# A change to a kernel

A Trainium2 kernel in raw Bass. Each change is traced through the code before it is run; then its result is given, and at the end why.

## The inputs

The reference program's inputs, by name, type and shape:

~~~text
L0_attn_x: float32 [1, 1024, 256]
L0_attn_wq: float32 [256, 2048]
L0_attn_w_down: float32 [256, 128]
L0_attn_w_up: float32 [128, 4096]
L0_attn_wo: float32 [2048, 256]
L0_ffn_router_w: float32 [64, 256]
L0_ffn_w1: float32 [64, 96, 256]
L0_ffn_v1: float32 [64, 96, 256]
L0_ffn_w2: float32 [64, 96, 256]
L0_c: float32 [1, 256]
L0_wmod: float32 [256, 1536]
L1_attn_ln_gamma: float32 [256]
L1_attn_ln_beta: float32 [256]
L1_attn_expand: float32 [1088, 256]
L1_attn_project: float32 [256, 512]
L1_attn_pos_mult: float32 []
L1_ffn_gate_w: float32 [8, 256]
L1_ffn_expert_wg: float32 [8, 352, 256]
L1_ffn_expert_wd: float32 [8, 256, 176]
L1_ffn_shared_wg: float32 [704, 256]
L1_ffn_shared_wd: float32 [256, 352]
L1_c: float32 [1, 256]
L1_wmod: float32 [256, 1536]
~~~

## The kernel

This version passes the check below. Parts that the changes do not touch are left out, as marked.

~~~python
from contextlib import ExitStack
import concourse.bass as bass
from concourse import mybir
F32 = mybir.dt.float32
F32R = mybir.dt.float32r
BF16 = mybir.dt.bfloat16
ALU = mybir.AluOpType
ACT = mybir.ActivationFunctionType
AX = mybir.AxisListType.X
P = 128
T = 1024
NT = T // P
D = 256
KD = D // P
# ... lines 15 to 20 stand in the diff
NSB = SLOTS // P
EPB = P // C0
QK1, EXP1 = D // 8, 2 * D
E1, K1, I1 = 8, 2, 176
SI1 = 2 * I1
def wait_pos(eng, sem, count):
    if not isinstance(count, int) or count > 0:
        eng.wait_ge(sem, count)
def modulation(nc, sb, src, cst, modv, x_res, load_sem):
    with ExitStack() as ctx:
        c_col = ctx.enter_context(nc.sbuf_tensor("c_col", [P, 2, KD], F32))
        s_col = ctx.enter_context(nc.sbuf_tensor("s_col", [P, 2, KD], F32))
        s_wide = ctx.enter_context(nc.sbuf_tensor("s_wide", [P, 2, KD, P], F32))
        wmod = ctx.enter_context(nc.sbuf_tensor("wmod", [P, 2, KD, 6 * D], F32))
        gneg = ctx.enter_context(nc.sbuf_tensor("gneg", [P, 2, 2, D], F32))
        gsign = ctx.enter_context(nc.sbuf_tensor("gsign", [P, 2, 2, D], F32))
        ps = [ctx.enter_context(nc.psum_tensor(f"mod_ps{i}", [P, 512], F32)) for i in range(6)]
        c_loaded, wmod_loaded, const_loaded = (nc.alloc_semaphore(n) for n in ("c_loaded", "wmod_loaded", "const_loaded"))
        silu_done, wide_done, mod_ready, mod_copied, gate_step = (
            nc.alloc_semaphore(n) for n in ("silu_done", "wide_done", "mod_ready", "mod_copied", "gate_step"))
        with nc.Block() as block:
            @block.sync
            def _(sp):
                for l in range(2):
                    sp.dma_start(c_col[:, l, :], src[f"L{l}_c"].rearrange("o (k p) -> p (o k)", p=P),
                                 allow_slow_non_contiguous=True).then_inc(c_loaded, 16)
                for l in range(2):
                    sp.dma_start(wmod[:, l], src[f"L{l}_wmod"].rearrange("(k p) n -> p k n", p=P)).then_inc(wmod_loaded, 16)
                sp.dma_start(x_res[:], src["L0_attn_x"].rearrange("o (n p) d -> p (o n) d", p=P)).then_inc(load_sem, 16)
                for dst, name in cst:
                    sp.dma_start(dst, src[name]).then_inc(const_loaded, 16)
                sp.wait_ge(load_sem, 16)
                sp.wait_ge(const_loaded, 16 * len(cst))
            @block.scalar
            def _(act):
                act.wait_ge(c_loaded, 32)
                act.activation(s_col[:], c_col[:], ACT.Silu).then_inc(silu_done, 1)
            @block.tensor
            def _(pe):
                pe.wait_ge(wmod_loaded, 32)
                pe.wait_ge(wide_done, 4)
                for l in range(2):
                    for n in range(3):
                        for k in range(KD):
                            mm = pe.matmul(ps[3 * l + n][:], s_wide[:, l, k, :], wmod[:, l, k, n * 512:(n + 1) * 512],
                                           start=(k == 0), stop=(k == KD - 1))
                        mm.then_inc(mod_ready, 1)
            @block.vector
            def _(dve):
                dve.wait_ge(silu_done, 1)
                for l in range(2):
                    for k in range(KD):
                        dve.tensor_copy(s_wide[:, l, k, :], s_col[:, l, k:k + 1].to_broadcast([P, P])).then_inc(wide_done, 1)
                for l in range(2):
                    for n in range(3):
                        dve.wait_ge(mod_ready, 3 * l + n + 1)
                        dve.tensor_copy(modv[:, l, n * 512:(n + 1) * 512], ps[3 * l + n][:]).then_inc(mod_copied, 1)
                dve.wait_ge(mod_copied, 6)
                m = modv[:].rearrange("p l (a b d) -> p l a b d", a=2, b=3)
                dve.tensor_scalar(m[:, :, :, 1, :], m[:, :, :, 1, :], 1.0, None, ALU.add).then_inc(gate_step, 1)
                dve.tensor_scalar(gneg[:], m[:, :, :, 2, :], -1.0, 0.25, ALU.mult, ALU.max).then_inc(gate_step, 1)
                dve.tensor_scalar(gsign[:], m[:, :, :, 2, :], 0.0, 2.0, ALU.is_ge, ALU.mult).then_inc(gate_step, 1)
# ... lines 83 to 86 left out
                for l in range(2):
                    dve.scalar_tensor_tensor(m[:, l, :, 2, :], gsign[:, l], -1.0, gneg[:, l], ALU.add, ALU.mult).then_inc(gate_step, 1)
                dve.wait_ge(gate_step, 7)
def norm_tiles(nc, tag, x, scale, shift, h, hT, ident, eps_col):
    with ExitStack() as ctx:
# ... lines 92 to 96 left out
        ps = [ctx.enter_context(nc.psum_tensor(f"{tag}_ps{i}", [P, 512], F32)) for i in range(4)]
# ... lines 98 to 100 left out
        with nc.Block() as block:
            @block.vector
            def _(dve):
                for t in range(NT):
                    dve.bn_stats(stats[:, t, :], x[:, t, :]).then_inc(stats_done, 1)
                for t in range(NT):
                    dve.wait_ge(stats_done, t + 1)
                    dve.bn_aggr(mv[:, t, :], stats[:, t, :]).then_inc(mv_done, 1)
                dve.wait_ge(mv_done, NT)
                for t in range(NT):
                    dve.scalar_tensor_tensor(z[:, t, :], x[:, t, :], mv[:, t, 0:1], scale, ALU.subtract, ALU.mult).then_inc(z_done, 1)
                    if t == 1:
                        dve.wait_ge(std_done, 1)
                        dve.reciprocal(rstd[:], std[:]).then_inc(rstd_done, 1)
                dve.wait_ge(rstd_done, 1)
                for t in range(NT):
                    dve.wait_ge(z_done, t + 1)
                    dve.scalar_tensor_tensor(h[:, t, :], z[:, t, :], rstd[:, t:t + 1], shift, ALU.mult, ALU.add).then_inc(h_done, 1)
            @block.scalar
            def _(act):
                act.wait_ge(mv_done, NT)
                act.activation(std[:], mv[:, :, 1], ACT.Sqrt, bias=eps_col[:]).then_inc(std_done, 1)
                if hT is not None:
                    for t in range(NT):
                        act.wait_ge(turned, t + 1)
                        act.activation(hT[:, :, t * P:(t + 1) * P], ps[t % 4][:, 0:KD * P].rearrange("p (k c) -> p k c", k=KD),
                                       ACT.Copy).then_inc(copied, 1)
            @block.tensor
            def _(pe):
                if hT is not None:
                    for t in range(NT):
                        pe.wait_ge(h_done, t + 1)
                        if t >= 4:
                            pe.wait_ge(copied, t - 3)
                        for k in range(KD):
                            mm = pe.transpose(ps[t % 4][:, k * P:(k + 1) * P], h[:, t, k * P:(k + 1) * P], ident[:])
                        mm.then_inc(turned, 1)
def latent(nc, src, hT, ckvT, w_down):
    with ExitStack() as ctx:
        ps = [ctx.enter_context(nc.psum_tensor(f"lat_ps{i}", [P, 512], F32)) for i in range(2)]
        lat_ready, lat_copied = nc.alloc_semaphore("lat_ready"), nc.alloc_semaphore("lat_copied")
        with nc.Block() as block:
            @block.tensor
            def _(pe):
                for c in range(2):
                    for k in range(KD):
                        mm = pe.matmul(ps[c][:], w_down[:, k, :], hT[:, k, c * 512:(c + 1) * 512], start=(k == 0), stop=(k == KD - 1))
                    mm.then_inc(lat_ready, 1)
            @block.vector
            def _(dve):
                for c in range(2):
                    dve.wait_ge(lat_ready, c + 1)
                    dve.tensor_copy(ckvT[:, c * 512:(c + 1) * 512], ps[c][:]).then_inc(lat_copied, 1)
def attention0(nc, src, hT, ckvT, outT, rope, ident, ident_b, mask_b):
    with ExitStack() as ctx:
        def sb(name, shape, dt=F32):
            return ctx.enter_context(nc.sbuf_tensor(name, shape, dt))
        def ps(name):
            return ctx.enter_context(nc.psum_tensor(name, [P, 512], F32))
        w_q = [sb(f"w_q{b}", [P, KD, DH]) for b in range(2)]
        w_kv = [sb(f"w_kv{b}", [P, 2 * DH]) for b in range(2)]
        qkT = [sb(f"qkT{b}", [P, 2, T]) for b in range(2)]
# ... lines 163 to 169 stand in the diff
        s_ps = [ctx.enter_context(nc.psum_tensor(f"s_ps{b}", [P, 2, 512], F32)) for b in range(2)]
        t_ps, o_ps, pj_ps = [ps("t_ps0"), ps("t_ps1")], ps("o_ps"), ps("pj_ps")
        def sem(n):
            return nc.alloc_semaphore("a0_" + n)
        w_ready = [sem("w_ready0"), sem("w_ready1")]
        proj_done, ab_done, v_done, rope_done, qk_turned, qk_copied = (
            sem(n) for n in ("proj_done", "ab_done", "v_done", "rope_done", "qk_turned", "qk_copied"))
        s_ready, max_done, exp_done, recip_done, norm_done = (
            sem(n) for n in ("s_ready", "max_done", "exp_done", "recip_done", "norm_done"))
        t_ready = [sem("t_ready0"), sem("t_ready1")]
        t_copied = [sem("t_copied0"), sem("t_copied1")]
        pv_done, o_copied, pool_steps = sem("pv_done"), sem("o_copied"), sem("pool_steps")
        wq_d = src["wq_split"].rearrange("(k p) n -> p k n", p=P)
        wkv_d = src["L0_attn_w_up"]
        def scores_view(slot, i):
            w = (i + 1) * P
            if w <= 512:
                return s_ps[slot][:, 0:1, 0:w], [(0, 0, w)]
            return s_ps[slot][:, 0:2, 0:w // 2], [(0, 0, w // 2), (1, w // 2, w)]
        def steps(eng, step):
            for i in range(NT):
                step(0, i, 0)
            with eng.Fori(0, (H - 2) // 2) as pair:
                for u in (1, 2):
                    for i in range(NT):
# ... lines 195 to 201 stand in the diff
                h, i, u = h - 1, i + NT, 1 - u
            if i >= NT:
                h, i, u = h + 1, i - NT, 1 - u
            return h, i, u, h * NT + i
        def real(h):
            return not isinstance(h, int) or 0 <= h < H
        with nc.Block() as block:
            @block.sync
            def _(sp):
                def load(h, b):
                    wait_pos(sp, proj_done, NT * (h - 1))
                    sp.dma_start(w_q[b][:], wq_d[:, :, bass.ds(h * DH, DH)]).then_inc(w_ready[b], 16)
                    sp.dma_start(w_kv[b][:], wkv_d[:, bass.ds(h * 2 * DH, 2 * DH)]).then_inc(w_ready[b], 16)
                load(0, 0)
                load(1, 1)
                with sp.Fori(1, H // 2) as pair:
                    for b in range(2):
                        load(2 * pair + b, b)
# ... lines 220 to 245 stand in the diff
                        _, parts = scores_view(i % 2, i)
                        d0 = i * P
                        for bank, lo, hi in parts:
                            last = hi == (i + 1) * P
                            if last:
                                pe.matmul(s_ps[i % 2][:, bank, d0 - lo:d0 - lo + P], ident_b[:], mask_b[:],
                                          start=True, stop=False, skip_group_check=True)
                            mm = pe.matmul(s_ps[i % 2][:, bank, 0:hi - lo], qkT[u][:, 0, i * P:(i + 1) * P],
                                           qkT[u][:, 1, lo:hi], start=not last, stop=True, skip_group_check=True)
                        mm.then_inc(s_ready, 1)
                    if real(hp):
                        pe.wait_ge(norm_done, g - 1)
# ... lines 258 to 268 stand in the diff
                        pe.wait_ge(t_copied[0], g - 1)
# ... lines 270 to 282 stand in the diff
            def _(dve):
                def rope_products(i, n, b):
                    dve.wait_ge(proj_done, n + 1)
                    wait_pos(dve, rope_done, n - 1)
                    x = pj_ps[:, 0:2 * DH].rearrange("p (a d) -> p a d", a=2)
                    half = DH // 2
                    dve.tensor_tensor(rope_a[b][:], x, rope[:, 0, i], ALU.mult)
                    dve.tensor_tensor(rope_b[b][:, :, 0:half], x[:, :, half:DH], rope[:, 1, i, :, 0:half], ALU.mult)
                    dve.tensor_tensor(rope_b[b][:, :, half:DH], x[:, :, 0:half], rope[:, 1, i, :, half:DH],
                                      ALU.mult).then_inc(ab_done, 1)
# ... lines 293 to 299 stand in the diff
                                          negate=True).then_inc(max_done, 1)
                    if real(hp):
                        dve.wait_ge(t_ready[0], g - 1)
                        wait_pos(dve, pv_done, g - 3)
                        w = min(tp + 1, 4)
                        dve.tensor_copy(probsT[tp % 2][:, 0:w, :], t_ps[0][:, 0:w * P].rearrange("p (a c) -> p a c", a=w))\
# ... lines 306 to 317 stand in the diff
            @block.scalar
# ... lines 319 to 325 stand in the diff
                    act.activation(v_sb[u][:, i, :], pj_ps[:, 2 * DH:3 * DH], ACT.Copy).then_inc(v_done, 1)
# ... lines 327 to 336 stand in the diff
                        out = probs[i % 4][:, 0:(i + 1) * P].rearrange("p (a c) -> p a c", a=len(parts))
                        act.activation(out, view, ACT.Exp, bias=nmax[:, i % 4:i % 4 + 1],
                                       accum_out=rowsum[:, i % 4:i % 4 + 1]).then_inc(exp_done, 1)
                    if real(hp) and tp >= 4:
                        act.wait_ge(t_ready[1], hp * 4 + tp - 3)
                        wait_pos(act, pv_done, g - 3)
# ... lines 343 to 373 stand in the diff
        wo = ctx.enter_context(nc.sbuf_tensor("wo", [P, H, D], F32))
        part = [ctx.enter_context(nc.sbuf_tensor(f"wo_part{i}", [P, D], F32)) for i in range(2)]
        ps = [ctx.enter_context(nc.psum_tensor(f"wo_ps{i}", [P, 512], F32)) for i in range(2)]
        wo_loaded, y_ready, gated, added = (nc.alloc_semaphore(n) for n in ("wo_loaded", "wo_ready", "wo_gated", "wo_added"))
        with nc.Block() as block:
            @block.sync
            def _(sp):
                sp.dma_start(wo[:], src["L0_attn_wo"].rearrange("(h p) d -> p h d", p=P)).then_inc(wo_loaded, 16)
            @block.tensor
            def _(pe):
                pe.wait_ge(wo_loaded, 16)
                for t in range(NT):
                    if t >= 2:
                        pe.wait_ge(gated, t - 1)
                    for h in range(H):
                        mm = pe.matmul(ps[t % 2][:, 0:D], outT[:, h, t * P:(t + 1) * P], wo[:, h, :], start=(h == 0), stop=(h == H - 1))
                    mm.then_inc(y_ready, 1)
            @block.vector
            def _(dve):
                for t in range(NT):
                    dve.wait_ge(y_ready, t + 1)
                    dve.tensor_tensor(part[t % 2][:], ps[t % 2][:, 0:D], gate, ALU.mult).then_inc(gated, 1)
                    dve.wait_ge(gated, t + 1)
                    dve.tensor_tensor(x_res[:, t, :], x_res[:, t, :], part[t % 2][:], ALU.add).then_inc(added, 1)
def route0(nc, src, h, hT, hw_hi, hw_lo, onehot, posT, ident):
    with ExitStack() as ctx:
        def sb(name, shape, dt=F32):
            return ctx.enter_context(nc.sbuf_tensor(name, shape, dt))
        def sem(n):
            return nc.alloc_semaphore("r0_" + n)
        rw = sb("rw", [P, KD, E0])
        ones_b, before_b = sb("ones_b", [P, P], BF16), sb("before_b", [P, P], BF16)
        slot_c = sb("slot_c", [P, C0])
        nmax, total, inv = sb("r_nmax", [P, NT]), sb("r_total", [P, NT]), sb("r_inv", [P, NT])
        shifted, ex, marked = sb("r_shifted", [P, NT, E0]), sb("r_ex", [P, NT, E0]), sb("r_marked", [P, NT, E0])
        top = sb("r_top", [P, NT, K0])
        chosen, chosen_b = sb("r_chosen", [P, NT, E0]), sb("r_chosen_b", [P, NT, E0], BF16)
        off, place = sb("r_off", [P, NT, E0]), sb("r_place", [P, NT, E0])
        wts = sb("r_wts", [P, NT, E0])
        ps = [ctx.enter_context(nc.psum_tensor(f"r_ps{i}", [P, 512], F32)) for i in range(4)]
        loaded, logits_ready, shifted_done, exp_done, step_done, chosen_done, pos_ready, place_done, turned, split_hi = (
            sem(n) for n in ("loaded", "logits_ready", "shifted_done", "exp_done", "step_done", "chosen_done", "pos_ready",
                             "place_done", "turned", "split_hi"))
        logits = ps[0][:].rearrange("p (n e) -> p n e", n=NT)
        pos = ps[1][:].rearrange("p (n e) -> p n e", n=NT)
        with nc.Block() as block:
            @block.sync
            def _(sp):
                sp.dma_start(rw[:], src["router_t"]).then_inc(loaded, 16)
                sp.dma_start(ones_b[:], src["ones_b"]).then_inc(loaded, 16)
                sp.dma_start(before_b[:], src["before_b"]).then_inc(loaded, 16)
                sp.dma_start(slot_c[:], src["slot_c"]).then_inc(loaded, 16)
            @block.tensor
            def _(pe):
                pe.wait_ge(loaded, 64)
                for n in range(NT):
                    for k in range(KD):
# ... lines 431 to 439 left out
                for n in range(NT):
                    mm = pe.transpose(ps[2 + n // 4][0:E0, (n % 4) * P:(n % 4 + 1) * P], place[:, n, :], ident[:])
# ... lines 442 to 444 left out
            def _(act):
                act.wait_ge(shifted_done, 1)
                act.activation(ex[:], shifted[:], ACT.Exp).then_inc(exp_done, 1)
# ... lines 448 to 454 left out
            def _(dve):
# ... lines 456 to 462 left out
                dve.tensor_tensor(shifted[:], logits, nmax[:].unsqueeze(2).to_broadcast([P, NT, E0]), ALU.add).then_inc(shifted_done, 1)
                dve.wait_ge(exp_done, 1)
# ... lines 465 to 472 left out
                after(dve.tensor_tensor(wts[:], ex[:], chosen[:], ALU.mult))
                after(dve.tensor_reduce(total[:], wts[:], AX, ALU.add))
                after(dve.reciprocal(inv[:], total[:]))
                after(dve.tensor_tensor(wts[:], wts[:], inv[:].unsqueeze(2).to_broadcast([P, NT, E0]), ALU.mult))
                after(dve.tensor_scalar(off[:], chosen[:], -100.0, 100.0, ALU.mult, ALU.add))
                dve.wait_ge(pos_ready, 1)
                after(dve.tensor_tensor(off[:], off[:], pos, ALU.add))
                after(dve.tensor_scalar(place[:], off[:], 200.0, None, ALU.min))
                dve.sem_inc(place_done, 1)
# ... lines 482 to 492 left out
def gather0(nc, src, hw_hi, hw_lo, onehot, xgT, wg):
    with ExitStack() as ctx:
        own = ctx.enter_context(nc.sbuf_tensor("own_b", [P, SLOTS], BF16))
        ps = [ctx.enter_context(nc.psum_tensor(f"g_ps{i}", [P, 512], F32)) for i in range(4)]
        own_loaded, g_ready, g_copied = (nc.alloc_semaphore(n) for n in ("own_loaded", "g_ready", "g_copied"))
        groups = [(s, k) for s in range(SLOTS // 512) for k in range(KD + 1)]
        with nc.Block() as block:
# ... lines 500 to 513 left out
            def _(dve):
                dve.wait_ge(own_loaded, 16)
                for q, (s, k) in enumerate(groups):
# ... lines 517 to 520 left out
                    else:
                        dve.tensor_tensor(wg[:, cols], ps[q % 4][:], own[:, cols], ALU.mult).then_inc(g_copied, 1)
def experts0(nc, src, xgT, wg, posT, gate, x_res):
    with ExitStack() as ctx:
        def sb(name, shape, dt=F32):
            return ctx.enter_context(nc.sbuf_tensor(name, shape, dt))
# ... lines 527 to 555 left out
        def real(b):
            return not isinstance(b, int) or 0 <= b < NSB
        with nc.Block() as block:
# ... lines 559 to 573 left out
            def _(pe):
# ... lines 575 to 578 left out
                def step(b, u):
                    if real(b):
# ... lines 581 to 592 left out
                    if real(b - 1):
# ... lines 594 to 599 left out
                    if real(b - 2):
# ... lines 601 to 612 left out
            def _(act):
                def step(b, u):
                    if real(b):
# ... lines 616 to 618 left out
                    if real(b - 1):
# ... lines 620 to 624 left out
            def _(dve):
                def step(b, u):
                    if real(b):
                        dve.wait_ge(sil_done, b + 1)
                        dve.tensor_tensor(act_v[u % 2][:], sil[u % 2][:], up_ps[0:F0, P:2 * P], ALU.mult).then_inc(act_v_done, 1)
                        dve.wait_ge(act_v_done, b + 1)
                        wait_pos(dve, y_ready, b - 1)
                        dve.tensor_tensor(act_w[u % 2][:], act_v[u % 2][:], up_ps[0:F0, 2 * P:3 * P], ALU.mult).then_inc(act_done, 1)
# ... lines 633 to 637 left out
                    if real(b - 1):
# ... lines 639 to 643 left out
                for t in range(NT):
                    dve.tensor_tensor(part[t % 2][:], sum_ps[:, t // 2, t % 2, :], gate, ALU.mult).then_inc(gated, 1)
                    dve.wait_ge(gated, t + 1)
                    dve.tensor_tensor(x_res[:, t, :], x_res[:, t, :], part[t % 2][:], ALU.add).then_inc(added, 1)
def project1(nc, src, hT, qT, kT, value, catT, bias, mask_b):
    LOC, VAL, PRE = 2 * QK1, 2 * QK1 + EXP1 - D, EXP1
    with ExitStack() as ctx:
        def sb(name, shape, dt=F32):
            return ctx.enter_context(nc.sbuf_tensor(name, shape, dt))
# ... lines 653 to 658 left out
        ps = [ctx.enter_context(nc.psum_tensor(f"p1_ps{i}", [P, 512], F32)) for i in range(8)]
        w_loaded, pos_loaded, pos_abs, pos_ln, pos_step = (sem(n) for n in ("w_loaded", "pos_loaded", "pos_abs", "pos_ln", "pos_step"))
        qk_ready, qk_copied, v_ready, v_gate, v_done, l_ready, l_gate, l_done = (
            sem(n) for n in ("qk_ready", "qk_copied", "v_ready", "v_gate", "v_done", "l_ready", "l_gate", "l_done"))
        with nc.Block() as block:
# ... lines 664 to 669 left out
            def _(pe):
# ... lines 671 to 679 left out
                for t in range(NT):
                    if t >= 2:
                        pe.wait_ge(v_done, t - 1)
# ... lines 683 to 686 left out
                for q in range(4):
                    c, half = q // 2, q % 2
                    pe.wait_ge(qk_copied, 4)
# ... lines 690 to 696 left out
            def _(act):
# ... lines 698 to 701 left out
                for t in range(NT):
                    act.wait_ge(v_ready, t + 1)
                    if t >= 2:
                        act.wait_ge(v_done, t - 1)
# ... lines 706 to 712 left out
            def _(dve):
                dve.wait_ge(pos_loaded, 32)
                dve.scalar_tensor_tensor(pos_e[:, 0:1], pm[:], -1.0, pm[:], ALU.mult, ALU.min).then_inc(pos_abs, 1)
# ... lines 716 to 718 left out
                dve.tensor_tensor(pos_s[:, 1:2], pos_s[:, 0:1], pos_l[:], ALU.add).then_inc(pos_step, 1)
                for j in range(2):
                    for c in range(2):
                        dve.wait_ge(qk_ready, 2 * j + c + 1)
                        dve.tensor_scalar((kT if j else qT)[:, c * 512:(c + 1) * 512], ps[2 * j + c][0:QK1, :],
                                          1.0 if j else QK1 ** -0.5, None, ALU.mult).then_inc(qk_copied, 1)
                dve.wait_ge(pos_step, 2)
                dve.tensor_scalar(bias[:], bias[:], pos_s[:, 1:2], None, ALU.mult).then_inc(pos_step, 1)
                dve.wait_ge(pos_step, 3)
                dve.tensor_tensor(bias[:, T - P:T], bias[:, T - P:T], mask_b[:], ALU.add).then_inc(pos_step, 1)
                for t in range(NT):
                    dve.wait_ge(v_gate, t + 1)
                    dve.tensor_tensor(value[:, t, :], gate_v[t % 2][:], ps[4 + t % 2][:, 0:D], ALU.mult).then_inc(v_done, 1)
                for q in range(4):
                    c, half = q // 2, q % 2
                    dve.wait_ge(l_gate, q + 1)
                    dve.tensor_tensor(catT[:, c, half * 512:(half + 1) * 512], gate_l[q % 2][:], ps[2 * (q % 2)][:],
                                      ALU.mult).then_inc(l_done, 1)
def attend1(nc, src, qT, kT, value, catT, bias, hm, gate, x_res, ident):
    with ExitStack() as ctx:
        def sb(name, shape, dt=F32):
            return ctx.enter_context(nc.sbuf_tensor(name, shape, dt))
# ... lines 741 to 744 left out
        probs = [sb(f"probs1_{i}", [P, T]) for i in range(3)]
        probsT = [sb(f"probs1T{i}", [P, NT, P]) for i in range(2)]
        nmax, rowsum, rinv = sb("nmax1", [P, NT]), sb("rowsum1", [P, NT]), sb("rinv1", [P, NT])
        part = [sb(f"part1_{i}", [P, 2, D]) for i in range(2)]
        s_ps = [ctx.enter_context(nc.psum_tensor(f"s1_ps{b}", [P, 2, 512], F32)) for b in range(2)]
        t_ps = [ctx.enter_context(nc.psum_tensor(f"t1_ps{b}", [P, 512], F32)) for b in range(2)]
        o_ps = ctx.enter_context(nc.psum_tensor("o1_ps", [P, 512], F32))
        y_ps = ctx.enter_context(nc.psum_tensor("y1_ps", [P, 512], F32))
        w_loaded, s_ready, biased, max_done, exp_done, recip_done, norm_done, pv_done, o_copied, y_ready, y_step, added = (
            sem(n) for n in ("w_loaded", "s_ready", "biased", "max_done", "exp_done", "recip_done", "norm_done", "pv_done",
                             "o_copied", "y_ready", "y_step", "added"))
# ... lines 756 to 762 left out
        with nc.Block() as block:
# ... lines 764 to 767 left out
            def _(pe):
                for i in range(NT + 3):
# ... lines 770 to 776 left out
                    if 0 <= p < NT:
                        pe.wait_ge(norm_done, p + 1)
                        for j in range(p // 4 + 1):
                            wait_pos(pe, t_copied[j], p if j == 0 else p - 4)
                            for kb in range(4 * j, min(4 * j + 4, p + 1)):
                                mm = pe.transpose(t_ps[j][:, (kb % 4) * P:(kb % 4 + 1) * P], probs[p % 3][:, kb * P:(kb + 1) * P], ident[:])
                            mm.then_inc(t_ready[j], 1)
                    y = i - 3
                    if 0 <= y < NT:
                        pe.wait_ge(w_loaded, 16)
                        pe.wait_ge(o_copied, y + 1)
# ... lines 788 to 791 left out
                    if 0 <= p < NT:
# ... lines 793 to 795 left out
                        wait_pos(pe, o_copied, p)
                        for v in range(2):
                            for kb in range(p + 1):
                                mm = pe.matmul(o_ps[:, v * P:(v + 1) * P], value[:, kb, v * P:(v + 1) * P], probsT[p % 2][:, kb, :],
                                               start=(kb == 0), stop=(kb == p))
                        mm.then_inc(pv_done, 1)
            @block.vector
            def _(dve):
                for i in range(NT + 3):
                    if i < NT:
                        dve.wait_ge(s_ready, i + 1)
                        wait_pos(dve, exp_done, i - 1)
                        off = (NT - 1 - i) * P
                        dve.tensor_tensor(halves(s_sb[i % 2][:, 0:(i + 1) * P], i), view(i % 2, i),
                                          halves(bias[:, off:off + (i + 1) * P], i), ALU.add).then_inc(biased, 1)
# ... lines 811 to 813 left out
                    if 0 <= p < NT:
                        dve.wait_ge(t_ready[0], p + 1)
                        wait_pos(dve, pv_done, p - 1)
# ... lines 817 to 819 left out
                    if i < NT:
                        dve.wait_ge(exp_done, i + 1)
                        dve.reciprocal(rinv[:, i:i + 1], rowsum[:, i:i + 1]).then_inc(recip_done, 1)
                    y = i - 3
                    if 0 <= y < NT:
                        dve.wait_ge(y_ready, y + 1)
                        dve.tensor_tensor(part[y % 2][:, 0, :], y_ps[:, 0:D], hm[:, y, :], ALU.add).then_inc(y_step, 1)
                        dve.wait_ge(y_step, 2 * y + 1)
                        dve.tensor_tensor(part[y % 2][:, 1, :], part[y % 2][:, 0, :], gate, ALU.mult).then_inc(y_step, 1)
                        dve.wait_ge(y_step, 2 * y + 2)
                        dve.tensor_tensor(x_res[:, y, :], x_res[:, y, :], part[y % 2][:, 1, :], ALU.add).then_inc(added, 1)
                    if 0 <= p < NT:
                        dve.wait_ge(pv_done, p + 1)
                        dve.tensor_copy(catT[:, 2:4, p * P:(p + 1) * P], o_ps[:, 0:2 * P].rearrange("p (a c) -> p a c", a=2))\
                           .then_inc(o_copied, 1)
            @block.scalar
            def _(act):
                for i in range(NT + 2):
                    if i < NT:
                        act.wait_ge(max_done, i + 1)
                        act.activation(probs[i % 3][:, 0:(i + 1) * P], s_sb[i % 2][:, 0:(i + 1) * P], ACT.Exp, bias=nmax[:, i:i + 1],
                                       accum_out=rowsum[:, i:i + 1]).then_inc(exp_done, 1)
                    p = i - 2
                    if p >= 4:
                        act.wait_ge(t_ready[1], p - 3)
                        wait_pos(act, pv_done, p - 1)
# ... lines 846 to 849 left out
            def _(pool):
                for i in range(NT):
                    pool.wait_ge(recip_done, i + 1)
                    p = probs[i % 3][:, 0:(i + 1) * P]
                    pool.tensor_scalar(p, p, rinv[:, i:i + 1], 1.0, ALU.mult, ALU.mult).then_inc(norm_done, 1)
NE1 = E1 + 2
HI1 = I1 // 2
def route1(nc, src, hT, comb, h_hi, h_lo):
    with ExitStack() as ctx:
        def sb(name, shape, dt=F32):
            return ctx.enter_context(nc.sbuf_tensor(name, shape, dt))
# ... lines 861 to 866 left out
        ps = ctx.enter_context(nc.psum_tensor("r1_ps", [P, 512], F32))
        loaded, logits_ready, shifted_done, exp_done, step_done, split_done = (
            nc.alloc_semaphore("r1_" + n) for n in ("loaded", "logits_ready", "shifted_done", "exp_done", "step_done", "split_done"))
# ... lines 870 to 872 left out
        with nc.Block() as block:
# ... lines 874 to 884 left out
            def _(act):
                act.activation(h_hi[:], hT[:], ACT.Copy).then_inc(split_done, 1)
                act.wait_ge(shifted_done, 1)
                act.activation(prob[:], shifted[:], ACT.Exp).then_inc(exp_done, 1)
            @block.vector
            def _(dve):
# ... lines 891 to 899 left out
                dve.tensor_tensor(shifted[:], logits, wide(nmax[:]), ALU.add).then_inc(shifted_done, 1)
                dve.wait_ge(exp_done, 1)
                after(dve.tensor_reduce(total[:], prob[:], AX, ALU.add))
                after(dve.reciprocal(inv[:], total[:]))
                after(dve.tensor_tensor(prob[:], prob[:], wide(inv[:]), ALU.mult))
# ... lines 905 to 910 left out
                dve.tensor_reduce(above_n[:], above[:], AX, ALU.add)
                for n in range(NT):
                    ins = dve.tensor_tensor_scan(rank[:, n, :], one_t[:], equal[:, n, :], 0.0, ALU.mult, ALU.add)
                after(ins)
                after(dve.tensor_tensor(rank[:], rank[:], wide(above_n[:]), ALU.add))
                after(dve.scalar_tensor_tensor(ok[:], rank[:], float(K1), equal[:], ALU.is_le, ALU.mult))
                after(dve.tensor_tensor(ok[:], ok[:], above[:], ALU.add))
                after(dve.tensor_tensor(wts[:], prob[:], ok[:], ALU.mult))
                after(dve.tensor_reduce(wsum[:], wts[:], AX, ALU.add))
                after(dve.tensor_scalar(wsum[:], wsum[:], 1e-20, None, ALU.add))
                after(dve.reciprocal(inv[:], wsum[:]))
                after(dve.tensor_tensor(comb[:, :, 0:E1], wts[:], wide(inv[:]), ALU.mult))
                dve.wait_ge(split_done, 1)
                after(dve.tensor_tensor(h_lo[:], hT[:], h_hi[:], ALU.subtract))
def experts1(nc, src, h_hi, h_lo, comb, gate, x_res):
    with ExitStack() as ctx:
        def sb(name, shape, dt=F32):
            return ctx.enter_context(nc.sbuf_tensor(name, shape, dt))
# ... lines 929 to 943 left out
        acc_zero, pool_steps = sem("acc_zero"), sem("pool_steps")
# ... lines 945 to 952 left out
        def real(e):
            return not isinstance(e, int) or 0 <= e < NE1
        with nc.Block() as block:
# ... lines 956 to 967 left out
            def _(pool):
                def step(e, b):
                    if not real(e):
# ... lines 971 to 973 left out
                    pool.sem_inc(pool_steps, 1)
# ... lines 975 to 981 left out
            def _(pe):
                def step(e, b):
                    if real(e):
# ... lines 985 to 994 left out
                    if real(e - 1):
# ... lines 996 to 1006 left out
            def _(act):
                def step(e, b):
                    if not real(e):
# ... lines 1010 to 1022 left out
            def _(dve):
                def step(e, b):
                    if real(e):
                        for q in range(5):
                            if q < 4:
                                dve.wait_ge(sil_done, 4 * e + q + 1)
                                wait_pos(dve, lo_done, 4 * e + q - 1)
                                dve.tensor_tensor(prod[q % 2][:], sil[q % 2][:], up_ps[q % 2][0:HI1, 1, :], ALU.mult).then_inc(prod_done, 1)
# ... lines 1031 to 1036 left out
                    if real(e - 1):
                        for t in range(NT):
# ... lines 1039 to 1041 left out
                            dve.scalar_tensor_tensor(acc[:, t, :], dn_ps[t % 4][:, 0:D], w, acc[:, t, :], ALU.mult, ALU.add).then_inc(summed, 1)
# ... lines 1043 to 1045 left out
                for t in range(NT):
                    dve.wait_ge(summed, NT * (NE1 - 1) + t + 1)
                    dve.tensor_tensor(acc[:, t, :], acc[:, t, :], gate, ALU.mult).then_inc(last_step, 1)
                dve.wait_ge(last_step, NT)
                dve.tensor_tensor(x_res[:], x_res[:], acc[:], ALU.add).then_inc(last_step, 1)
def rest(nc, src, x_res, row, ident, ident_b, mask_b, eps_col, stop):
    with ExitStack() as ctx:
        def sb(name, shape, dt=F32):
            return ctx.enter_context(nc.sbuf_tensor(name, shape, dt))
        posT, xgT, wg = sb("posT", [P, T], BF16), sb("xgT", [P, KD, SLOTS]), sb("wg", [P, SLOTS])
        with ExitStack() as inner:
# ... lines 1057 to 1059 left out
            with ExitStack() as routing:
                h = routing.enter_context(nc.sbuf_tensor("h1", [P, NT, D], F32))
                hT = routing.enter_context(nc.sbuf_tensor("h1T", [P, KD, T], F32))
                norm_tiles(nc, "ln1", x_res, row(0, 4), row(0, 3), h, hT, ident, eps_col)
                route0(nc, src, h, hT, hw_hi, hw_lo, onehot, posT, ident)
# ... lines 1065 to 1068 left out
    with ExitStack() as ctx:
        def sb(name, shape, dt=F32):
            return ctx.enter_context(nc.sbuf_tensor(name, shape, dt))
# ... lines 1072 to 1082 left out
        norm_tiles(nc, "ln2", x_res, row(1, 1), row(1, 0), hm, None, ident, eps_col)
        norm_tiles(nc, "ln3", hm, rows[:, 0, :], rows[:, 1, :], h, hT, ident, eps_col)
        project1(nc, src, hT, qT, kT, value, catT, bias, mask_b)
        attend1(nc, src, qT, kT, value, catT, bias, hm, row(1, 2), x_res, ident)
    if stop < 4:
        return
    with ExitStack() as ctx:
        def sb(name, shape, dt=F32):
            return ctx.enter_context(nc.sbuf_tensor(name, shape, dt))
        h_hi, h_lo, comb = sb("h3_hi", [P, KD, T], F32R), sb("h3_lo", [P, KD, T], F32R), sb("comb", [P, NT, NE1])
        with nc.sbuf_tensor("h3", [P, NT, D], F32) as h, nc.sbuf_tensor("h3T", [P, KD, T], F32) as hT:
            norm_tiles(nc, "ln4", x_res, row(1, 4), row(1, 3), h, hT, ident, eps_col)
# ... lines 1095 to 1103 left out
def build(nc, src, out, stop=99):
    with ExitStack() as ctx:
        def sb(name, shape, dt=F32):
            return ctx.enter_context(nc.sbuf_tensor(name, shape, dt))
        x_res = sb("x_res", [P, NT, D])
        modv = sb("modv", [P, 2, 6 * D])
        ident, ident_b = sb("ident", [P, P]), sb("ident_b", [P, P], BF16)
# ... lines 1111 to 1115 left out
        consts = [(ident[:], "ident"), (ident_b[:], "ident_b"), (mask_b[:], "mask_b"), (eps_col[:], "eps")]
        with ExitStack() as inner:
            outT = inner.enter_context(nc.sbuf_tensor("outT", [P, H, T], F32))
            with ExitStack() as first:
                rope = first.enter_context(nc.sbuf_tensor("rope", [P, 2, NT, 2, DH], F32))
# ... lines 1121 to 1123 left out
                with nc.sbuf_tensor("h0", [P, NT, D], F32) as h:
                    norm_tiles(nc, "ln0", x_res, row(0, 1), row(0, 0), h, hT, ident, eps_col)
                ckvT = first.enter_context(nc.sbuf_tensor("ckvT", [P, T], F32))
                latent(nc, src, hT, ckvT, w_down)
                attention0(nc, src, hT, ckvT, outT, rope, ident, ident_b, mask_b)
            output0(nc, src, outT, row(0, 2), x_res)
        if stop > 1:
            rest(nc, src, x_res, row, ident, ident_b, mask_b, eps_col, stop)
        store(nc, x_res, out)
def laid_out(inputs):
# ... lines 1134 to 1136 left out
    wq = a["L0_attn_wq"].reshape(D, H, DH // 2, 2).transpose(0, 1, 3, 2).reshape(D, H * DH)
    wup = a["L0_attn_w_up"].reshape(P, H, 2, DH)
    wk = wup[:, :, 0].reshape(P, H, DH // 2, 2).transpose(0, 1, 3, 2).reshape(P, H, 1, DH)
    wup = np.concatenate([wk, wup[:, :, 1:]], axis=2).reshape(P, H * 2 * DH)
    inv_freq = (1.0 / 10000.0 ** (np.arange(0, DH, 2, dtype=f32) / f32(DH))).astype(f32)
# ... lines 1142 to 1144 left out
    table = np.stack([table * f32(DH ** -0.5), table], axis=2)
    table = table.reshape(2, NT, P, 2, DH).transpose(2, 0, 1, 3, 4)
    upper = np.arange(P)[None, :] > np.arange(P)[:, None]
    bf = np.dtype("bfloat16")
    out = {
# ... lines 1150 to 1152 left out
        "rope": table, "ident": np.eye(P, dtype=f32), "ident_b": np.eye(P).astype(bf),
# ... lines 1154 to 1191 left out
~~~

## The check

Each version is built for the chip and then run in the instruction-level simulator with its race detector on. The run must end, and the outputs must be finite and agree with the reference within bounds. A version can fail by a data race, a semaphore race, a deadlock, NaN or inf, wrong values, a read of memory that it has not written, or a refusal by the build. The simulator fills memory that was never written with NaN and refuses most reads of bytes that still belong to an earlier tile.

## Change 1, to the kernel above

~~~diff
--- before.py
+++ after.py
@@ -15,6 +15,7 @@
 H = 16
 DH = 128
 LAG = 6
+QLAG = 2
 EPS = 1e-5
 E0, K0, F0, C0 = 64, 8, 96, 32
 SLOTS = E0 * C0
@@ -163,7 +164,7 @@
         v_sb = [sb(f"v_sb{b}", [P, NT, DH]) for b in range(2)]
         rope_a = [sb(f"rope_a{b}", [P, 2, DH]) for b in range(2)]
         rope_b = [sb(f"rope_b{b}", [P, 2, DH]) for b in range(2)]
-        rope_r = [sb(f"rope_r{b}", [P, 2, DH]) for b in range(2)]
+        rope_r = [sb(f"rope_r{b}", [P, 2, DH]) for b in range(4)]
         probs = [sb(f"probs{b}", [P, T]) for b in range(4)]
         probsT = [sb(f"probsT{b}", [P, NT, P]) for b in range(2)]
         nmax, rowsum, rinv = sb("nmax", [P, 4]), sb("rowsum", [P, 4]), sb("rinv", [P, 4])
@@ -195,7 +196,7 @@
                         step(2 * pair + u, i, u % 2)
             for i in range(NT):
                 step(H - 1, i, (H - 1) % 2)
-            for i in range(2):
+            for i in range(3):
                 step(H, i, H % 2)
         def at(h, i, u):
             if i < 0:
@@ -220,26 +221,24 @@
             @block.tensor
             def _(pe):
                 def project(h, i, u, n):
-                    wait_pos(pe, qk_copied, n)
+                    wait_pos(pe, v_done, n)
                     pe.wait_ge(w_ready[u], 16 * h + 32 - 16 * u)
                     for k in range(KD):
                         pe.matmul(pj_ps[:, 0:DH], hT[:, k, i * P:(i + 1) * P], w_q[u][:, k, :],
                                   start=(k == 0), stop=(k == KD - 1))
                     pe.matmul(pj_ps[:, DH:3 * DH], ckvT[:, i * P:(i + 1) * P], w_kv[u][:],
                               start=False, stop=True, skip_group_check=True).then_inc(proj_done, 1)
-                def turn_qk(n, b):
+                def turn_qk(n, b, g):
                     pe.wait_ge(rope_done, n + 1)
-                    pe.wait_ge(v_done, n + 1)
+                    wait_pos(pe, o_copied, g - 2)
                     for j in range(2):
-                        mm = pe.transpose(pj_ps[:, j * P:(j + 1) * P], rope_r[b][:, j, :], ident[:])
+                        mm = pe.transpose(o_ps[:, (2 + j) * P:(3 + j) * P], rope_r[b][:, j, :], ident[:])
                     mm.then_inc(qk_turned, 1)
                 def step(h, i, u):
                     g = h * NT + i
                     hn, tn, un, n = at(h, i + LAG, u)
                     hp, tp, up, _ = at(h, i - 2, u)
-                    hl = at(h, i + LAG - 1, u)[0]
-                    if real(hl):
-                        turn_qk(n - 1, (i + 1) % 2)
+                    hl = at(h, i + LAG - QLAG, u)[0]
                     if real(h):
                         pe.wait_ge(qk_copied, g + 1)
                         wait_pos(pe, exp_done, g - 1)
@@ -258,11 +257,12 @@
                         for j in range(tp // 4 + 1):
                             before = g - 2 if j == 0 else hp * 4 + tp - 4
                             wait_pos(pe, t_copied[j], before)
-                            blocks = range(4 * j, min(4 * j + 4, tp + 1))
-                            for kb in blocks:
+                            for kb in range(4 * j, min(4 * j + 4, tp + 1)):
                                 mm = pe.transpose(t_ps[j][:, (kb % 4) * P:(kb % 4 + 1) * P],
                                                   probs[tp % 4][:, kb * P:(kb + 1) * P], ident[:])
                             mm.then_inc(t_ready[j], 1)
+                    if real(hl):
+                        turn_qk(n - QLAG, (i + LAG - QLAG) % 4, g)
                     if real(hn):
                         project(hn, tn, un, n)
                     if real(hp):
@@ -270,13 +270,16 @@
                         if tp >= 4:
                             pe.wait_ge(t_copied[1], hp * 4 + tp - 3)
                         wait_pos(pe, o_copied, g - 2)
+                        if real(hl):
+                            pe.wait_ge(qk_copied, n - QLAG + 1)
                         for kb in range(tp + 1):
                             mm = pe.matmul(o_ps[:, 0:P], v_sb[up][:, kb, :], probsT[tp % 2][:, kb, :],
                                            start=(kb == 0), stop=(kb == tp))
                         mm.then_inc(pv_done, 1)
                 for n in range(LAG):
-                    if n:
-                        turn_qk(n - 1, (n - 1) % 2)
+                    if n >= QLAG:
+                        wait_pos(pe, qk_copied, n - QLAG)
+                        turn_qk(n - QLAG, (n - QLAG) % 4, 0)
                     project(0, n, 0, n)
                 steps(pe, step)
             @block.vector
@@ -293,7 +296,15 @@
                 def step(h, i, u):
                     g = h * NT + i
                     hn, tn, un, n = at(h, i + LAG, u)
+                    h1, t1, _, _ = at(h, i - 1, u)
                     hp, tp, up, _ = at(h, i - 2, u)
+                    ho, to, _, _ = at(h, i - 3, u)
+                    if real(ho):
+                        dve.wait_ge(pv_done, g - 2)
+                        dve.tensor_copy(outT[:, ho, to * P:(to + 1) * P], o_ps[:, 0:P]).then_inc(o_copied, 1)
+                    if real(h1):
+                        dve.wait_ge(exp_done, g)
+                        dve.reciprocal(rinv[:, t1 % 4:t1 % 4 + 1], rowsum[:, t1 % 4:t1 % 4 + 1]).then_inc(recip_done, 1)
                     if real(h):
                         dve.wait_ge(s_ready, g + 1)
                         dve.tensor_reduce(nmax[:, i % 4:i % 4 + 1], scores_view(i % 2, i)[0], mybir.AxisListType.XY, ALU.max,
@@ -306,12 +317,6 @@
                            .then_inc(t_copied[0], 1)
                     if real(hn):
                         rope_products(tn, n, i % 2)
-                    if real(h):
-                        dve.wait_ge(exp_done, g + 1)
-                        dve.reciprocal(rinv[:, i % 4:i % 4 + 1], rowsum[:, i % 4:i % 4 + 1]).then_inc(recip_done, 1)
-                    if real(hp):
-                        dve.wait_ge(pv_done, g - 1)
-                        dve.tensor_copy(outT[:, hp, tp * P:(tp + 1) * P], o_ps[:, 0:P]).then_inc(o_copied, 1)
                 for n in range(LAG):
                     rope_products(n, n, n % 2)
                 steps(dve, step)
@@ -319,7 +324,7 @@
             def _(act):
                 def copy_qk(i, u, n):
                     act.wait_ge(qk_turned, n + 1)
-                    act.activation(qkT[u][:, :, i * P:(i + 1) * P], pj_ps[:, 0:2 * P].rearrange("p (a c) -> p a c", a=2),
+                    act.activation(qkT[u][:, :, i * P:(i + 1) * P], o_ps[:, 2 * P:4 * P].rearrange("p (a c) -> p a c", a=2),
                                    ACT.Copy).then_inc(qk_copied, 1)
                 def copy_v(i, u, n):
                     act.wait_ge(ab_done, n + 1)
@@ -327,10 +332,8 @@
                 def step(h, i, u):
                     g = h * NT + i
                     hn, tn, un, n = at(h, i + LAG, u)
-                    hl, tl, ul, nl = at(h, i + LAG - 1, u)
+                    hl, tl, ul, nl = at(h, i + LAG - QLAG, u)
                     hp, tp, up, _ = at(h, i - 2, u)
-                    if real(hl):
-                        copy_qk(tl, ul, nl)
                     if real(h):
                         act.wait_ge(max_done, g + 1)
                         view, parts = scores_view(i % 2, i)
@@ -343,31 +346,34 @@
                         w = tp - 3
                         act.activation(probsT[tp % 2][:, 4:4 + w, :], t_ps[1][:, 0:w * P].rearrange("p (a c) -> p a c", a=w),
                                        ACT.Copy).then_inc(t_copied[1], 1)
+                    if real(hl):
+                        copy_qk(tl, ul, nl)
                     if real(hn):
                         copy_v(tn, un, n)
                 for n in range(LAG):
-                    if n:
-                        copy_qk(n - 1, 0, n - 1)
+                    if n >= QLAG:
+                        copy_qk(n - QLAG, 0, n - QLAG)
                     copy_v(n, 0, n)
                 steps(act, step)
             @block.gpsimd
             def _(pool):
-                def rope_sum(n, b):
+                def rope_sum(n, b, r):
                     pool.wait_ge(ab_done, n + 1)
-                    wait_pos(pool, qk_turned, n - 1)
-                    pool.tensor_tensor(rope_r[b][:], rope_a[b][:], rope_b[b][:], ALU.add).then_inc(rope_done, 1)
+                    wait_pos(pool, qk_turned, n - 3)
+                    pool.tensor_tensor(rope_r[r][:], rope_a[b][:], rope_b[b][:], ALU.add).then_inc(rope_done, 1)
                 def step(h, i, u):
                     g = h * NT + i
                     hn, _, _, n = at(h, i + LAG, u)
+                    h1, t1, _, _ = at(h, i - 1, u)
+                    if real(h1):
+                        pool.wait_ge(recip_done, g)
+                        pool.sem_inc(pool_steps, 1)
+                        p = probs[t1 % 4][:, 0:(t1 + 1) * P]
+                        pool.tensor_scalar(p, p, rinv[:, t1 % 4:t1 % 4 + 1], 1.0, ALU.mult, ALU.mult).then_inc(norm_done, 1)
                     if real(hn):
-                        rope_sum(n, i % 2)
-                    if real(h):
-                        pool.wait_ge(recip_done, g + 1)
-                        pool.sem_inc(pool_steps, 1)
-                        p = probs[i % 4][:, 0:(i + 1) * P]
-                        pool.tensor_scalar(p, p, rinv[:, i % 4:i % 4 + 1], 1.0, ALU.mult, ALU.mult).then_inc(norm_done, 1)
+                        rope_sum(n, i % 2, (i + LAG) % 4)
                 for n in range(LAG):
-                    rope_sum(n, n % 2)
+                    rope_sum(n, n % 2, n % 4)
                 steps(pool, step)
 def output0(nc, src, outT, gate, x_res):
     with ExitStack() as ctx:
~~~

### Trace

1. Hunks in order.
- `QLAG = 2` is added beside `LAG = 6`.
- `rope_r` goes from 2 to 4 buffers (each [P, 2, 128] F32, 1 KiB per partition).
- `steps`: the tail goes from two to three trips of `step(H, i, ...)`.
- PE: `project` waits on `v_done` instead of `qk_copied`. `turn_qk` writes `o_ps` columns 256:512 instead of `pj_ps`, drops its `v_done` wait and gains an `o_copied` wait. It moves behind the probability transposes and lags by two. PV gains a `qk_copied` wait. The prologue gains a `qk_copied` wait.
- DVE: the `o_ps` copy moves to `ho` (step g-3), and the reciprocal to `h1` (step g-1).
- ACT: `copy_qk` reads `o_ps` columns 256:512 and moves later.
- Pool: `rope_sum` uses `rope_r[n % 4]` and waits for `qk_turned` n-3. The normalisation runs one step later.

2. `rope_r` with four buffers. `rope_sum(n, ...)` writes slot n % 4 and waits for `qk_turned >= n - 3`, so the transpose of item n-4, the last reader of that slot, is complete. In a step n = g+6, and `(i + LAG) % 4` equals n % 4 because NT = 8. PE reads `(i + LAG - QLAG) % 4` = (n-2) % 4 for item n-2. The slots agree, and `rope_done >= n-1` covers the write. Added space is 2 KiB per partition; no total can be formed from the printed lines. This closes.

3. The tail. At h = 16, i = 0, 1, 2, g = 128, 129, 130. The reciprocal and normalisation for g-1 = 127 occur at 128. PV for g-2 = 127 occurs at 129 with `norm_done >= 128`. The output copy for g-3 = 127 occurs at 130 with `pv_done >= 128`. All 128 outputs are written, so three trips are needed and present.

4. `project` and `pj_ps`. Could it overwrite a bank still being read? `project(n)` waits for `v_done >= n`, the ACT copy of item n-1. `copy_v` itself waits for `ab_done`, signalled by the third DVE product. Both readers have finished, and the transposes no longer use this bank. This closes.

5. `o_ps` in the steady state, g = 10. One bank now holds PV in 0:128 and the transposes in 256:512. The Trainium skill's PSUM page says that two engines may not touch the same bank and quadrant at once, even in disjoint columns.
DVE copies item 7 after `pv_done >= 8` and raises `o_copied` to 8. PE's `turn_qk(14, ..., 10)` waits for `o_copied >= 8`, so it follows that copy. ACT `copy_qk` waits for `qk_turned >= 15`, so it also follows DVE's read. PV for item 8 then waits for `qk_copied >= n - QLAG + 1` = 15, so it follows ACT's read. DVE's next copy waits for that PV. The chain DVE, PE, ACT, PE, DVE is closed. The next `turn_qk(15)` comes after that PV, hence after `copy_qk(14)`.

6. `has_written` in the shared bank: can a transpose clear the bits of an open PV group? The transposes are issued before `kb == 0` and the group is finished before the next turn. PV's first matmul has `start=(kb == 0)`. MATMULs start and complete in program order on PE. No group is interrupted.

7. The prologue. For n = 2..5 PE runs `wait_pos(pe, qk_copied, n - QLAG)` and then `turn_qk(n - QLAG, ...)`. At n = 2 the count is 0, and nothing was turned before. At n = 3 it waits for 1 and writes item 1. At n = 5 it waits for 3 and writes item 3, so items 0 to 2 were copied out. After n = 5, item 3 sits in `o_ps` columns 256:512 and ACT's copy of it will make `qk_copied` 4.

8. First main step, g = 0. Step 5's protection rests on a PV between two turns, but here there has been none. What orders `turn_qk(4)` behind ACT's copy of item 3?
- h = 0, n = 6, `hl` = 0 is real, so `turn_qk(4, 0, 0)` is issued.
- `pe.wait_ge(qk_copied, g + 1)` asks for 1, not 4. `wait_pos(pe, exp_done, g - 1)` is skipped.
- `hp` is -1, not real: no `norm_done` or `t_copied` wait, and no PV.
- Inside `turn_qk`: `rope_done >= 5`, and `o_copied` with -2 is skipped.

9. Could one of those waits imply `qk_copied >= 4` indirectly? `rope_done` 5 needs `ab_done` 5, `proj_done` 5 and `qk_turned >= 1`. None depends on `copy_qk(3)`. The latest PE wait on `v_done` is `project(5)` with 5, raised by `copy_v(4)`. ACT's prologue order is `copy_qk(2)`, `copy_v(4)`, `copy_qk(3)`, `copy_v(5)`, so this reaches only item 2. `project(6)`, which would wait for `v_done >= 6` and hence item 3, comes after `turn_qk(4)` in the step.
So ACT's read `o_ps[:, 2 * P:4 * P]` of item 3 and PE's write to the same columns for item 4 are unordered.

10. The next steps. At g = 1, `turn_qk(5)` needs item 4 copied (count 5). PE has `qk_copied >= 2` and `v_done >= 6`, which reaches item 3 only; `exp_done` with 0 is skipped. The gap recurs.
At g = 2, `turn_qk(6)` needs count 6. `project(7)` waited for `v_done` 7, reaching count 5. `norm_done >= 1` concerns item 0's exponential. The gap recurs. PV first runs in step 2 and waits for `qk_copied >= 7`, so from g = 3 onwards the pattern of step 5 holds.

11. Remaining places. Deadlock: PE at g needs `norm_done` g-1, which Pool issues at its step g-1 from the DVE reciprocal there, fed by ACT's exponential of g-2. ACT's `copy_qk` at g needs PE's turn, which needs `o_copied` g-2 from the start of DVE step g. DVE's rope products at g need `project(n)`, issued after the turn and before PV. No cycle appears.
`probs[i % 4]`: the exponential for g follows `s_ready` g+1, which PE issues after its step g-2 transposes of item g-4. This closes.
`qkT[u]`: item n-2 is head h+1 for i >= 4, written after the scores of head h-1, through `qk_turned`. This closes.
New operands are legal: ACT and DVE read PSUM, while Pool touches only SBUF.

12. Forecast. The steady state is sound, but three turns at g = 0, 1, 2 lack the wait that the prologue turns have and that PV supplies later. The accesses are unordered on every schedule, whether or not they overlap in time; a detector based on ordering meets the first at `turn_qk(4)` against `copy_qk(3)`. A data race in `o_ps` is expected, ahead of any wrong value.

Verdict before the run: it fails with a data race (chance of passing: 5 in 100).

### Result

The version failed with a data race.

~~~text
PsumBankConflict: PSUM bank conflict (core 0): PE WRITE(o_ps) and the earlier Activation READ(o_ps) both use PSUM bank 6, partitions 0-31, and nothing orders them: the earlier instruction is Activation instruction #19 and engine PE is only synchronized with Activation instructions through #18.
Prior Instruction I-1974 : ACT Activation wait:S[a0_qk_turned]>=4 out=[dt.float32@qkT0_set+384:[[2048, 128], [1024, 2], [1, 128]]] in=[dt.float32@o_ps_set+256:[[512, 128], [1, 256]], 0, 1, 0] func=ActivationFunctionType.Copy  update:S[a0_qk_copied]++1
Current Instruction I-375 :  PE Matmult wait:S[a0_rope_done]>=5 out=[dt.float32@o_ps_set+256:[[512, 128], [1, 128]]] in=[dt.float32@ident_set:[[128, 128], [1, 128]], dt.float32@rope_r0_set:[[256, 128], [1, 128]]] start_tensor_calc=True stop_tensor_calc=True is_transpose=True tile_size=(128, 128) tile_position=(0, 0) 
~~~

## Trying a fix

Steps 8 to 10 found this fault. ACT's `qk_turned` >= 4 marks `copy_qk(3)`, instruction #19; PE's `rope_done` >= 5 into `rope_r0` marks `turn_qk(4)`. Both use bank 6. Moving the prologue's wait into `turn_qk` covers g = 0, 1 and 2 alike.

~~~diff
--- before.py
+++ after.py
@@ -230,4 +230,5 @@
                               start=False, stop=True, skip_group_check=True).then_inc(proj_done, 1)
                 def turn_qk(n, b, g):
+                    wait_pos(pe, qk_copied, n)
                     pe.wait_ge(rope_done, n + 1)
                     wait_pos(pe, o_copied, g - 2)
@@ -279,5 +280,4 @@
                 for n in range(LAG):
                     if n >= QLAG:
-                        wait_pos(pe, qk_copied, n - QLAG)
                         turn_qk(n - QLAG, (n - QLAG) % 4, 0)
                     project(0, n, 0, n)
~~~

Every turn of item n now waits until ACT has copied items 0 to n-1, so g = 0, 1 and 2 are ordered; later PV waits already imply this count. At g = 0 the copy sits in ACT's prologue; at g = 1 and 2 it sits in the preceding ACT step, whose inputs PE has already issued. No cycle or new space appears. A hidden fault in a left-out line is the main risk. Chance of passing: 91 in 100.

The patched version passed the check.

The run confirms that turns ordered behind the earlier copies pass the check; the patched version was not run on a chip. The patch cures the fault and keeps the whole change: both buffer lag and the shared bank stay. It gives up only the unordered start of the turns at g = 0, 1 and 2. No run tested the turns at g = 1 and 2 alone. The printed code shows no other place to mend.

## Why change 1 failed

The rule is that of the PSUM page of the Trainium skill: different engines may not use one bank and quadrant at once.

On a chip. The hardware does not arbitrate, so an overlap there raises an error and returns wrong data, and an early write would replace item 3. Whether the two overlap in time on a chip is not run.

Before the change, `project(n)` itself waited for `qk_copied >= n` ahead of each turn.

The trace in hindsight. The forecast of a data race was right, and by the real cause. Steps 8 and 9 decided it. Step 10's further gaps, turns 5 and 6, recount correctly (5 and 6 copies needed, 4 and 5 assured), but the first run stopped before them; the patched version closes them with the same wait. Its pass also settles, for the simulator, the steady-state chain of step 5 (with the added wait in it as well), the tail of step 3 and the deadlock doubt of step 11. No finding that decided the case rested on a left-out line.

To carry over. When a change moves a result into a PSUM bank whose reuse is ordered by a later pipeline stage, run the first main steps by hand, where that stage is not yet real, and check that another wait covers each reuse.
